# A change to a kernel

A Trainium2 kernel in raw Bass. Each change is traced through the code before it is run; then its result is given, and at the end why.

## The inputs

From the reference program:

~~~python
kernel_name = 'mk_adaln_ffn_d1_seqx_r4_611d1b'
_drawn_inputs = setup_inputs
def setup_inputs(seed: int=0):
    np.random.seed(seed)
    _w = jnp.asarray
    def _rec_inputs():
        import jax
        import jax.numpy as jnp
        _rk = jax.random.key(seed)
        x = -7.109e-05 + 0.9999 * jax.random.normal(jax.random.fold_in(_rk, 1), (64, 64, 1024), jnp.float32)
        _lenS = 64 - jax.random.randint(jax.random.fold_in(_rk, 7), (64,), 0, max(1, 64 // 4) + 1, jnp.int32)
        _lenS2 = 64 - jax.random.randint(jax.random.fold_in(_rk, 8), (64,), 0, max(1, 64 // 4) + 1, jnp.int32)
        itok_B_0_15 = jax.random.randint(jax.random.fold_in(_rk, 11), (64,), 0, 16, jnp.int32)
        return (x, itok_B_0_15)
    x, itok_B_0_15 = _rec_inputs()
    def _L0_cond_setup():
        import jax, jax.numpy as jnp
        import numpy as np
        NUM_CONDITIONS = 16
        IN_CH = 64
        OUT_CH = 64
        B = 64
        T = 1024
        key = jax.random.key(seed)
        k_x, k_w, k_c = jax.random.split(key, 3)
        x = jax.random.normal(k_x, (B, IN_CH, T), dtype=jnp.float32)
        bound = float(np.sqrt(6.0 / IN_CH))
        weights = jax.random.uniform(k_w, (NUM_CONDITIONS, IN_CH, OUT_CH), dtype=jnp.float32, minval=-bound, maxval=bound)
        condition = jax.random.randint(k_c, (B,), 0, NUM_CONDITIONS, dtype=jnp.int64)
        return {'x': x, 'weights': weights, 'condition': condition}
    _L0_cond_all = _L0_cond_setup()
    _L0_cond_in = {k: v for k, v in _L0_cond_all.items() if k in ('weights',)}
    del _L0_cond_all
    def _L0_ffn_setup():
        import jax, jax.numpy as jnp
        import numpy as np
        TOP_K = 2
        key = jax.random.key(seed)
        k0, k1, k2 = jax.random.split(key, 3)
        B, S, D, H, E = (4, 512, 1024, 1024, 8)
        sc = 1.0 / np.sqrt(D).astype(np.float32)
        x = jax.random.normal(k0, (B, S, D), dtype=jnp.float32)
        W_gate = jax.random.normal(k1, (D, E), dtype=jnp.float32) * sc
        b_gate = jnp.zeros((E,), dtype=jnp.float32)
        W_e = jax.random.normal(k2, (E, D, H), dtype=jnp.float32) * sc
        b_e = jnp.zeros((E, H), dtype=jnp.float32)
        return {'x': x, 'W_gate': W_gate, 'b_gate': b_gate, 'W_e': W_e, 'b_e': b_e}
    _L0_ffn_all = _L0_ffn_setup()
    _L0_ffn_in = {k: v for k, v in _L0_ffn_all.items() if k in ('W_gate', 'b_gate', 'W_e', 'b_e')}
    del _L0_ffn_all
    return {'x': x, 'itok_B_0_15': itok_B_0_15, 'L0_cond_weights': _L0_cond_in['weights'], 'L0_ffn_W_gate': _L0_ffn_in['W_gate'], 'L0_ffn_b_gate': _L0_ffn_in['b_gate'], 'L0_ffn_W_e': _L0_ffn_in['W_e'], 'L0_ffn_b_e': _L0_ffn_in['b_e']}
def setup_inputs(seed=0):
    import zlib
    import numpy as np
    out = dict(_drawn_inputs(seed))
    spreads = {'L0_ffn_b_gate': (0.0, 0.1), 'L0_ffn_b_e': (0.0, 0.1)}
    factors = {}
    for name, (base, spread) in spreads.items():
        noise = np.random.default_rng([zlib.crc32(name.encode()), seed]).standard_normal(out[name].shape)
        drawn = base * np.exp(spread * noise) if base else spread * noise
        out[name] = jnp.asarray(drawn.astype(out[name].dtype))
    for name, factor in factors.items():
        out[name] = (out[name] * factor).astype(out[name].dtype)
    return out
~~~

## The kernel

This version passes the check below. Parts that the changes do not touch are left out, as marked.

~~~python
from contextlib import ExitStack
import numpy as np
import concourse.bass as bass
from concourse import mybir
from concourse.alu_op_type import AluOpType as ALU
P = 128
F32, F32R, BF16 = mybir.dt.float32, mybir.dt.float32r, mybir.dt.bfloat16
I32, U32 = mybir.dt.int32, mybir.dt.uint32
ACTF = mybir.ActivationFunctionType
AX = mybir.AxisListType
BANK = 512
class Chain:
    def __init__(self, eng, sem):
        self.eng, self.sem, self.base, self.n = eng, sem, 0, 0
    def turn(self, base):
        self.base, self.n = base, 0
    def __call__(self, ins):
        self.n += 1
        ins.then_inc(self.sem, 1)
        self.eng.wait_ge(self.sem, self.base + self.n)
def build(nc, x, itok, cond_w, gate_w, gate_b, exp_w, exp_b, out, y_dram, table):
    B, C, D = x.shape
    NCOND = cond_w.shape[0]
    E, _, H = exp_w.shape
    TOK = B * C
    PAIR = P // C
    KD = D // P
    NH = H // BANK
    NTILE = TOK // P
    G = 4
    NG = NTILE // G
    STORED = 2
    TPE = TOK // P
    NT = 2 * TOK // P + E - 1
# ... lines 35 to 40 stand in the diff
    RAW = 4
# ... lines 42 to 47 stand in the diff
            return ctx.enter_context(nc.sbuf_tensor(name, shape, dt))
        def pb(ctx, name, shape, dt=F32):
            return ctx.enter_context(nc.psum_tensor(name, shape, dt))
        def sem(name):
            return both.enter_context(nc.semaphore(name))
        w_hi = sb(both, "w_hi", [P, 4 * HALF], F32R)
        w_lo = sb(both, "w_lo", [P, 4 * HALF], F32R)
# ... lines 55 to 63 stand in the diff
        filled = sb(both, "filled", [1, 1], I32)
        tile_c = sb(both, "tile_c", [1, NL], I32)
# ... lines 66 to 69 left out
        s_yg = [sem(f"s_yg{i}") for i in range(2)]
        s_tab = sem("s_tab")
        s_first = sem("s_first")
        s_sc = [sem(f"s_sc{i}") for i in range(2)]
        s_ixg = sem("s_ixg")
        s_copy = [sem(f"s_copy{i}") for i in range(2)]
        s_sp = sem("s_sp")
        s_step = sem("s_step")
        def load_chunk(sp, row, k):
            sp.dma_start(raw[:, k % RAW, :], w_rows[bass.ds(row, P), :]).then_inc(s_raw[k % RAW], 16)
        def copies(sp, first, last):
            for c in range(first, last + 1):
                if c >= 2:
                    sp.wait_ge(s_copy[c % 2], c // 2 * 16)
                at = slice((G - STORED) * P, G * P) if c == 0 else \
                    slice((c - 1) * G * P, ((c - 1) * G + G - STORED) * P)
                sp.dma_start(out[at, :], x_rows[at, :]).then_inc(s_copy[c % 2], 16)
        def split_hi(act, h, src=raw):
            for k in range(RAW):
                at = (h % 4) * HALF + k * H
                act.wait_ge(s_raw[k], h * 16 + 16)
                nc.scalar.copy(w_hi[:, bass.ds(at, H)], src[:, k, :]).then_inc(s_hi, 1)
        def split_lo(dve, h, src=raw):
            for k in range(RAW):
                at = (h % 4) * HALF + k * H
                dve.wait_ge(s_raw[k], h * 16 + 16)
                dve.wait_ge(s_hi, h * RAW + (k + 1))
# ... lines 97 to 108 stand in the diff
        with ExitStack() as ph:
            xs = rows
# ... lines 111 to 113 left out
            wg = sb(ph, "wg", [P, KD, E])
            wg2 = sb(ph, "wg2", [P, KD, 2 * E], F32R)
            stack = sb(ph, "stack", [2 * E, E])
            LT = sb(ph, "LT", [2 * E, G * P])
# ... lines 118 to 124 stand in the diff
            rev_i = sb(ph, "rev_i", [P, E], I32)
            rev = sb(ph, "rev", [P, E])
            it_i = sb(ph, "it_i", [1, NL], I32)
            it_f = sb(ph, "it_f", [1, NL])
            toks = sb(ph, "toks", [P, 2, G], U32)
# ... lines 130 to 133 left out
            w12 = sb(ph, "w12", [P, 2, G])
            oh = sb(ph, "oh", [P, 2, G, E])
            mask = sb(ph, "mask", [P, G, E], BF16)
            seen = sb(ph, "seen", [P, G + 1, E], BF16)
            picked = sb(ph, "picked", [P, 2, G, E])
            rank_f = sb(ph, "rank_f", [P, 2, G])
            rank = sb(ph, "rank", [P, 2, G], I32)
            rank_tile = sb(ph, "rank_tile", [P, 2, G], I32)
            rank_row = sb(ph, "rank_row", [P, 2, G], I32)
            col = sb(ph, "col", [P, 2, G])
# ... lines 144 to 154 left out
            psY = [pb(ph, f"psY{i}", [P, D]) for i in range(2)]
            psT = pb(ph, "psT", [P, KD, P])
# ... lines 157 to 159 left out
            def turned(w, g, s=None):
                at = w[:, bass.ds((g % 2) * (G * D) + 2 * HALF, G * D)].rearrange("p (k c) -> p k c", k=KD)
# ... lines 162 to 166 left out
            s_gw = sem("s_gw")
            s_fill = sem("s_fill")
# ... lines 169 to 174 left out
            s_yc = sem("s_yc")
# ... lines 176 to 191 left out
            with nc.Block() as block:
                @block.sync
                def _(sp):
                    def load(row, s):
                        sp.dma_start(xs[:, s, :], x_rows[bass.ds(row, P), :]).then_inc(s_xin[s], 16)
                    sp.dma_start(cond[:, :], itok).then_inc(s_cw, 16)
                    for i in range(PAIR):
                        sp.dma_start(cw[C * i:C * (i + 1), :, :],
                                     cond_w.rearrange("n c d -> c n d")).then_inc(s_cw, 16)
# ... lines 201 to 207 stand in the diff
                        sp.dma_start(out[bass.ds((g * G + s) * P, P), :], xs[:, s, :]).then_inc(s_xout[s], 16)
                    def turn(g, first=False):
                        for s in range(G):
                            if s < STORED and not first:
                                store(g, G - STORED + s)
                            sp.wait_ge(s_y, (g * G + s + 1) + G)
                            if s >= G - STORED and not first:
                                sp.wait_ge(s_xout[s], g * 16)
                            sp.sem_inc(s_sp, 1)
                            load(((g + 1) * G + s) * P, s)
                    turn(0, first=True)
                    with sp.Fori(1, NG - 1, 1) as g:
                        turn(g)
# ... lines 221 to 229 left out
                    for k in range(RAW):
                        sp.wait_ge(s_yout[k], 16 * NG)
                        sp.wait_ge(s_raw[k], 16)
# ... lines 233 to 239 stand in the diff
                @block.gpsimd
                def _(pool):
                    own = Chain(pool, s_clr)
                    own(nc.gpsimd.memset(ident[:, :], 0.0))
                    nc.gpsimd.memset(ones[:, :], 1.0)
                    own(nc.gpsimd.memset(ones_f[:, :], 1.0))
                    nc.gpsimd.affine_select(out=ident[:, :], in_=ident[:, :], compare_op=ALU.not_equal, fill=1.0,
                                            base=0, pattern=[[-1, P]], channel_multiplier=1)
                    own(nc.gpsimd.affine_select(out=before[:, :], in_=ones_f[:, :], compare_op=ALU.is_gt, fill=0.0,
                                                base=0, pattern=[[1, P]], channel_multiplier=-1))
# ... lines 250 to 261 stand in the diff
                        pool.sem_inc(s_step, 1)
                        for r in range(2):
                            for s in range(G):
                                pool.indirect_dma_start(
                                    out=table, out_offset=bass.IndirectOffsetOnAxis(ap=adr[:, p, r, s:s + 1], axis=0),
                                    in_=toks[:, p, s:s + 1], in_offset=None).then_inc(s_sc[p], 16)
                                if between is not None and (r, s) == (1, 1):
                                    between()
# ... lines 270 to 276 stand in the diff
                    pool.dma_start(y_dram[TOK:TOK + P, :], zero).then_inc(s_spare, 16)
                    turn(1, 1, 1)
                    pool.dma_start(out[TOK:TOK + P, :], zero).then_inc(s_spare, 16)
                    with pool.Fori(1, NG // 2 - 1, 1) as i:
                        turn(i * 2, 0, i)
# ... lines 282 to 288 stand in the diff
                        for s in range(G):
                            pool.wait_ge(s_yout[s], 16 * NG)
                        pool.wait_ge(s_spare, 32)
# ... lines 292 to 298 stand in the diff
                    pool.sem_inc(s_early, 1)
                @block.tensor
                def _(pe):
                    pe.sem_inc(s_y, G)
                    pe.sem_inc(s_g, 2)
                    def product(g, s):
# ... lines 305 to 307 left out
                        pe.wait_ge(s_yc, n + 1)
                        for h in range(D // BANK):
                            last = nc.tensor.matmul(psY[s % 2][:, h * BANK:(h + 1) * BANK], bd[:, s, :],
                                                    xs[:, s, h * BANK:(h + 1) * BANK], start=True, stop=True)
                        last.then_inc(s_y, 1)
                    def transposes(g, s):
                        n = g * G + s
                        pe.wait_ge(s_yc, n + 3)
                        for k in range(KD):
                            if k % (KD // 2) == 0:
                                pe.wait_ge(s_tc, n * 2 + (k // (KD // 2) + 1))
                            last = nc.tensor.transpose(psT[:, k, :], ys[:, s, k * P:(k + 1) * P], ident[:, :])
                            if k % (KD // 2) == KD // 2 - 1:
                                last.then_inc(s_t, 1)
                    def gate(g, part):
# ... lines 323 to 325 left out
                        for k in range(part * (KD // 2), (part + 1) * (KD // 2)):
                            nc.tensor.matmul(psG[0:2 * E, :], wg2[:, k, :], turned(w_hi, g)[:, k, :],
                                             start=(k == 0), stop=False, skip_group_check=True)
                            last = nc.tensor.matmul(psG[0:E, :], wg2[:, k, 0:E], turned(w_lo, g)[:, k, :],
                                                    start=False, stop=(k == KD - 1), skip_group_check=True)
                        if part == 1:
                            last.then_inc(s_g, 1)
                    def unstack(g):
                        pe.wait_ge(s_LT, g + 2)
                        pe.wait_ge(s_rr, g + 1)
                        for s in range(G):
                            at = sums_at.start + s * E
                            last = nc.tensor.matmul(psR[:, at:at + E], LT[:, s * P:(s + 1) * P], stack[:, :],
                                                    start=True, stop=True)
                        last.then_inc(s_u, 1)
# ... lines 341 to 347 left out
                    def turn(g, first=False, second=False, last=False):
                        for s in range(G):
                            if not (last and s >= G - 2):
                                product(g + (s + 2) // G, (s + 2) % G)
                            if not (last and s == G - 1):
                                transposes(g + (s + 1) // G, (s + 1) % G)
                            if s in (0, 1) and not first:
                                gate(g - 1, s)
                            if s == 0 and not (first or second):
                                ranks(g - 2)
                            if s == 2 and not first:
                                unstack(g - 1)
                    pe.wait_ge(s_const, 1)
                    def warm_up(n):
                        for _ in range(n):
                            nc.tensor.matmul(psY[0][:, 0:P], ones[:, :], before[:, :], start=True, stop=True)
# ... lines 364 to 368 left out
                    turn(0, first=True)
                    turn(1, second=True)
                    with pe.Fori(2, NG - 1, 1) as g:
                        turn(g)
                    turn(NG - 1, last=True)
                    gate(NG - 1, 0)
                    gate(NG - 1, 1)
                    ranks(NG - 2)
# ... lines 377 to 388 stand in the diff
                    act.wait_ge(s_bd0, 2)
                    regs = [act.alloc_register(f"cond{i}") for i in range(G * PAIR)]
                    def conditions(g):
                        act.load(regs, cond[0:1, bass.ds(g * (G * PAIR), G * PAIR)])
                    def diagonal(s):
                        for i in range(PAIR):
                            c = act.snap(regs[s * PAIR + i], min_val=0, max_val=NCOND - 1)
                            rows = slice(C * i, C * (i + 1))
                            nc.scalar.copy(bd[rows, s, C * i:C * (i + 1)],
                                           cw[rows, bass.ds(c, 1), :].rearrange("p o c -> p (o c)")).then_inc(s_bd, 1)
                    def high(g, s):
                        n = g * G + s
                        act.wait_ge(s_g, g + 1)
                        for b in range(2):
                            act.wait_ge(s_t, n * 2 + (b + 1))
                            ks = slice(b * (KD // 2), (b + 1) * (KD // 2))
                            nc.scalar.copy(turned(w_hi, g, s)[:, ks, :], psT[:, ks, :]).then_inc(s_thi, 1)
                    def logits_out(g):
                        act.wait_ge(s_g, g + 3)
                        nc.scalar.copy(LT[:, :], psG[0:2 * E, :]).then_inc(s_LT, 1)
                    def turn(g, first=False, last=False):
                        if not last:
                            conditions(g + 1)
                        for s in range(G):
                            n = g * G + s
# ... lines 414 to 420 stand in the diff
                            act.dma_start(y_dram[bass.ds(n * P, P), :], ys[:, s, :]).then_inc(s_yout[s], 16)
                            if s == G - 1 and not first:
                                logits_out(g - 1)
                            if not last:
                                diagonal(s)
# ... lines 426 to 428 left out
                    turn(0, first=True)
                    with act.Fori(1, NG - 1, 1) as g:
                        turn(g)
                    turn(NG - 1, last=True)
# ... lines 433 to 436 left out
                    act.wait_ge(s_scd, NG)
# ... lines 438 to 447 stand in the diff
                @block.vector
                def _(dve):
# ... lines 450 to 453 left out
                    dve.sem_inc(s_tc, 2)
                    dve.sem_inc(s_rr, 1)
                    own(V.memset(seen[:, :, :], 0.0))
# ... lines 457 to 463 stand in the diff
                    own(V.tensor_tensor(wg2[:, :, E:2 * E], wg[:, :, :], wg2[:, :, 0:E], ALU.subtract))
                    own(V.tensor_tensor(stack[:, :], ident[0:2 * E, 0:E], ident[0:2 * E, E:2 * E], ALU.add))
                    dve.sem_inc(s_gw2, 1)
                    def low(g, s):
                        n = g * G + s
                        dve.wait_ge(s_g, g + 1)
                        for b in range(2):
                            ks = slice(b * (KD // 2), (b + 1) * (KD // 2))
                            dve.wait_ge(s_thi, n * 2 + (b + 1))
                            V.tensor_tensor(turned(w_lo, g, s)[:, ks, :], psT[:, ks, :],
                                            turned(w_hi, g, s)[:, ks, :], ALU.subtract).then_inc(s_tc, 1)
                    def logits(g):
                        dve.wait_ge(s_u, g + 1)
                        V.tensor_tensor(L[:, :, :], psR[:, sums_at].rearrange("p (g e) -> p g e", e=E),
                                        gb[:, :].unsqueeze(1).to_broadcast(GE), ALU.add).then_inc(s_L, 1)
                    def choose(g, r):
# ... lines 480 to 489 left out
                        if r == 0:
                            own(V.scalar_tensor_tensor(L2[:, :, :], oh[:, 0, :, :], -3.0e38, L[:, :, :],
                                                       ALU.mult, ALU.add))
                    def masks():
                        own(V.tensor_tensor(mask[:, :, :], oh[:, 0, :, :], oh[:, 1, :, :], ALU.add))
                        own(V.tensor_copy(seen[:, 0, :], seen[:, G, :]))
                        for s in range(G):
                            own(V.tensor_tensor(seen[:, s + 1, :], seen[:, s, :], mask[:, s, :], ALU.add))
                        dve.sem_inc(s_mask, 1)
                    def slots(g, last=False):
                        dve.wait_ge(s_rank, g + 1)
                        if last:
                            own(V.tensor_copy(filled[:, :], psR[0:1, 0:1]))
                        own(V.tensor_tensor(picked[:, :, :, :], oh[:, :, :, :],
                                            psR[:, ranks_at].rearrange("p (g e) -> p g e", e=E).unsqueeze(1)
                                            .to_broadcast([P, 2, G, E]), ALU.mult))
# ... lines 506 to 518 stand in the diff
                        low(g, 1)
                        if not second:
                            slots(g - 2)
                        low(g, 2)
                        low(g, 3)
                        logits(g - 1)
                        choose(g - 1, 0)
                        if not last:
                            low(g + 1, 0)
                        choose(g - 1, 1)
                        masks()
                        if last:
                            slots(g - 1)
# ... lines 532 to 559 left out
                    base = prefix[:, side, E - 1:2 * E]
                    V.tensor_copy(tiles_n[:, :], base[:, E:E + 1])
                    own(V.tensor_scalar(jump[:, :], ntile[:, :], -1.0, TPE, ALU.mult, ALU.add))
                    SH = [1, NL, E - 1]
                    own(V.tensor_tensor(ge[:, :, :], it_f[:, :].unsqueeze(2).to_broadcast(SH),
                                        base[:, 1:E].unsqueeze(1).to_broadcast(SH), ALU.is_ge))
                    own(V.tensor_tensor(gej[:, :, :], ge[:, :, :], jump[:, 0:E - 1].unsqueeze(1).to_broadcast(SH),
                                        ALU.mult))
                    own(V.tensor_reduce(sums[:, 0, :], ge[:, :, :], AX.X, ALU.add))
                    own(V.tensor_reduce(sums[:, 1, :], gej[:, :, :], AX.X, ALU.add))
                    V.tensor_copy(tile_e[:, :], sums[:, 0, :])
                    V.tensor_tensor(tile_c[:, :], sums[:, 1, :], it_f[:, :], ALU.add)
# ... lines 572 to 588 stand in the diff
            s_mm = sem("s_mm")
            s_bo = sem("s_bo")
            s_out = sem("s_out")
            s_add = sem("s_add")
            def always(t, do):
                do()
            def guard(eng):
                n = eng.value_load(tiles_n[0:1, 0:1], min_val=SURE, max_val=NT)
                def there(t, do):
                    with eng.If(n > t):
                        do()
                return there
            with nc.Block() as block:
                @block.sync
                def _(sp):
                    def load_bias(e):
                        sp.wait_ge(s_split, e * KD + 1)
                        sp.sem_inc(s_sp, 1)
                        sp.dma_start(bias[:, bass.ds((e % 2) * H, H)],
                                     exp_b[bass.ds(e, 1), :].rearrange("o h -> (o h)").partition_broadcast(P)
                                     ).then_inc(s_bias, 16)
# ... lines 610 to 616 stand in the diff
                            sp.sem_inc(s_sp, 1)
                            load_chunk(sp, e * D + k * P, k)
# ... lines 619 to 621 left out
                def _(pool):
                    def regather(t, slot):
                        pool.wait_ge(s_tr, t - 1)
                        gather(pool, t, slot)
                    def scatter(t, slot, first=False):
# ... lines 627 to 640 stand in the diff
                        gather(pool, 1, 1)
                    regather(2, 0)
# ... lines 643 to 648 stand in the diff
                            t = i * 2 + (j + 1)
                            regather(t + 3, j)
                            scatter(t, (j + 1) % 2)
                    there = guard(pool)
                    FROM = SURE - 3
                    with pool.Fori(0, (NT - FROM) // 2, 1) as i:
                        for j in range(2):
                            t = i * 2 + (FROM + j)
                            there(t + 3, lambda: regather(t + 3, (FROM + 1 + j) % 2))
                            there(t, lambda: scatter(t, (FROM + j) % 2))
                    pool.wait_ge(s_add, pool.value_load(tiles_n[0:1, 0:1], min_val=SURE, max_val=NT) * 16)
                def split_to(eng, reg, target, body):
# ... lines 661 to 667 stand in the diff
                        e = eng.value_load(tile_e[0:1, bass.ds(v, 1)], min_val=0, max_val=E - 1)
                        split_to(eng, reg, eng.snap(e * 2 + 2), body)
                    def ahead(v):
                        t = eng.value_load(tile_s[0:1, bass.ds(v, 1)], min_val=0, max_val=2 * E)
# ... lines 672 to 681 stand in the diff
                    step(1, 1, always, first=True, ahead_too=False)
                    step(2, 0, always, first=True)
                    with eng.Fori(0, (SURE - 4) // 2, 1) as i:
                        for j in range(2):
                            step(i * 2 + (3 + j), (1 + j) % 2, always)
                    there = guard(eng)
                    FROM = SURE - 1
                    with eng.Fori(0, (NT - FROM) // 2, 1) as i:
                        for j in range(2):
                            step(i * 2 + (FROM + j), (FROM + j) % 2, there)
                    there(NT - 1, lambda: (needed(NT - 1), finish(NT - 1, (NT - 1) % 2, False)))
                    split_to(eng, reg, 2 * E, body)
# ... lines 694 to 706 stand in the diff
                        pe.wait_ge(s_alo, t + 3)
                        pe.wait_ge(s_split, e * KD + RAW)
                        pe.wait_ge(s_bo, t + 1)
                        for k in range(KD):
                            if k == RAW:
                                pe.wait_ge(s_split, (e + 1) * KD)
                            for a, ws in ((a_hi, (w_hi, w_lo)), (a_lo, (w_hi,))):
                                for w in ws:
                                    for h in range(NH):
                                        last = nc.tensor.matmul(
                                            psO[s][:, h * BANK:(h + 1) * BANK], a[:, s, k * P:(k + 1) * P],
                                            w[:, bass.ds(slot + (k * H + h * BANK), BANK)],
# ... lines 719 to 743 stand in the diff
                    tiles(act, "split_a", parts, finish, split_hi)
                @block.vector
# ... lines 746 to 755 stand in the diff
                        dve.wait_ge(s_bias, e * 16 + 16)
                        dve.wait_ge(s_mm, t + 3)
                        if not first:
# ... lines 759 to 765 stand in the diff
    import concourse.bacc as _bacc
    from concourse import mybir as _mybir
# ... lines 768 to 780 left out
    y_dram = nc.dram_tensor("y_rows", (tokens + P, features), F32).ap()
    table = nc.dram_tensor("slot_table", (experts * tokens, 1), U32).ap()
# ... lines 783 to 785 left out
~~~

## The check

Each version is built for the chip and then run in the instruction-level simulator with its race detector on. The run must end, and the outputs must be finite and agree with the reference within bounds. A version can fail by a data race, a semaphore race, a deadlock, NaN or inf, wrong values, a read of memory that it has not written, or a refusal by the build. The simulator fills memory that was never written with NaN and refuses most reads of bytes that still belong to an earlier tile.

## Change 1, to the kernel above

~~~diff
--- before.py
+++ after.py
@@ -35,6 +35,9 @@
     NL = NT + 3
     COLS = E * TPE
     ACOLS = COLS + TPE + E
+    Q = 4
+    R = P // Q
+    DQ = D // Q
     WARM = 40
     WARM_2 = 110
     LAND = 16 * 2 * G
@@ -42,6 +45,8 @@
     HALF = RAW * H
     SURE = 2 * TOK // P
     x_rows = x.rearrange("b c t -> (b c) t")
+    y_parts = y_dram.rearrange("n (q c) -> (n q) c", q=Q)
+    slots_at = table.rearrange("(i c) o -> i (c o)", i=R)
     w_rows = exp_w.rearrange("e (k p) h -> (e k p) h", p=P)
     with ExitStack() as both:
         def sb(ctx, name, shape, dt=F32):
@@ -55,9 +60,10 @@
         ys = sb(both, "ys", [P, G, D])
         raw = sb(both, "raw", [P, RAW, H])
         rows = sb(both, "rows", [P, G, D])
-        idx_g = sb(both, "idx_g", [P, 2], U32)
+        idx_g = sb(both, "idx_g", [P, 2, Q], U32)
+        part_q = sb(both, "part_q", [P, Q], U32)
         ident = sb(both, "ident", [P, P])
-        idx_all = sb(both, "idx_all", [P, ACOLS], U32)
+        idx_all = sb(both, "idx_all", [P, ACOLS, Q], U32)
         tile_e = sb(both, "tile_e", [1, NL], I32)
         tile_s = sb(both, "tile_s", [1, NL], I32)
         tiles_n = sb(both, "tiles_n", [1, 1], I32)
@@ -97,12 +103,14 @@
                 nc.vector.tensor_tensor(w_lo[:, bass.ds(at, H)], src[:, k, :], w_hi[:, bass.ds(at, H)],
                                         ALU.subtract).then_inc(s_split, 1)
         def fetch(pool, slot):
-            pool.indirect_dma_start(
-                out=rows[:, slot, :], out_offset=None, in_=y_dram,
-                in_offset=bass.IndirectOffsetOnAxis(ap=idx_g[:, slot:slot + 1], axis=0)).then_inc(s_yg[slot], 16)
+            for a in range(Q):
+                pool.indirect_dma_start(
+                    out=rows[:, slot, a * DQ:(a + 1) * DQ], out_offset=None, in_=y_parts,
+                    in_offset=bass.IndirectOffsetOnAxis(ap=idx_g[:, slot, a:a + 1], axis=0)).then_inc(s_yg[slot], 16)
         def gather(pool, t, slot):
             c = pool.value_load(tile_c[0:1, bass.ds(t, 1)], min_val=0, max_val=ACOLS - 1)
-            nc.gpsimd.tensor_copy(idx_g[:, slot:slot + 1], idx_all[:, bass.ds(c, 1)]).then_inc(s_ixg, 1)
+            nc.gpsimd.tensor_tensor(idx_g[:, slot:slot + 1, :], idx_all[:, bass.ds(c, 1), :],
+                                    part_q[:, :].unsqueeze(1), ALU.add).then_inc(s_ixg, 1)
             pool.wait_ge(s_ixg, t + 1)
             pool.sem_inc(s_step, 1)
             fetch(pool, slot)
@@ -118,7 +126,8 @@
             gb = sb(ph, "gb", [P, E])
             zero = raw[:, 0, :]
             warm = sb(ph, "warm", [1, 2])
-            spare = raw[:, 1, 0:COLS].bitcast(U32)
+            spare = raw[0:R, 1, :].bitcast(U32)
+            first = sb(ph, "first", [P, 2, Q], U32)
             before = sb(ph, "before", [P, P], BF16)
             ones = sb(ph, "ones", [P, P], BF16)
             ones_f = sb(ph, "ones_f", [P, P])
@@ -201,7 +210,6 @@
                     for s in range(G):
                         load(s * P, s)
                         if s == 0:
-                            sp.dma_start(wg[:, :, :], gate_w.rearrange("(k p) e -> p k e", p=P)).then_inc(s_gw, 16)
                             sp.dma_start(gb[:, :], gate_b.partition_broadcast(P)).then_inc(s_gw, 16)
                     def store(g, s):
                         sp.wait_ge(s_xin[s], g * 16 + 16)
@@ -233,7 +241,9 @@
                         sp.dma_start(ys[:, k, :], w_rows[bass.ds((RAW + k) * P, P), :]).then_inc(s_raw[k], 16)
                     sp.wait_ge(s_early, 1)
                     sp.wait_ge(s_sc[1], NG // 2 * LAND)
-                    sp.dma_start(idx_all[:, 0:COLS], table.rearrange("(p c) o -> p (c o)", p=P)).then_inc(s_tab, 16)
+                    for q in range(Q):
+                        sp.dma_start(idx_all[q * R:(q + 1) * R, 0:COLS, :].rearrange("p c a -> p (c a)"),
+                                     slots_at).then_inc(s_tab, 16)
                     copies(sp, 2, 3)
                     for s in range(G - STORED, G):
                         sp.wait_ge(s_xout[s], 16 * (NG - 1))
@@ -250,12 +260,16 @@
                     nc.gpsimd.iota(rev_i[:, :], pattern=[[-1, E]], base=E, channel_multiplier=0)
                     own(nc.gpsimd.iota(it_i[:, :], pattern=[[1, NL]], base=0, channel_multiplier=0))
                     pool.sem_inc(s_const, 1)
-                    nc.gpsimd.iota(toks[:, :, :], pattern=[[G * P, 2], [P, G]], base=0, channel_multiplier=1)
-                    nc.gpsimd.iota(spare, pattern=[[0, COLS]], base=TOK, channel_multiplier=1)
-                    nc.gpsimd.iota(idx_all[:, :], pattern=[[0, ACOLS]], base=TOK, channel_multiplier=1)
+                    own(nc.gpsimd.iota(toks[:, :, :], pattern=[[Q * G * P, 2], [Q * P, G]], base=0, channel_multiplier=Q))
+                    own(nc.gpsimd.iota(spare, pattern=[[0, COLS], [Q * R, Q]], base=Q * TOK, channel_multiplier=Q))
+                    for q in range(Q):
+                        at = slice(q * R, (q + 1) * R)
+                        own(nc.gpsimd.iota(idx_all[at, COLS:ACOLS, :], pattern=[[0, ACOLS - COLS], [Q * R, Q]],
+                                           base=Q * TOK, channel_multiplier=Q))
+                        own(nc.gpsimd.iota(part_q[at, :], pattern=[[0, Q]], base=q, channel_multiplier=0))
                     own(nc.gpsimd.memset(zero, 0.0))
                     pool.sem_inc(s_scd, 2)
-                    pool.dma_start(table.rearrange("(p c) o -> p (c o)", p=P), spare).then_inc(s_fill, 16)
+                    pool.dma_start(slots_at, spare).then_inc(s_fill, 16)
                     pool.wait_ge(s_fill, 16)
                     def turn(g, p, pairs, between=None):
                         pool.wait_ge(s_adr, g + 1)
@@ -270,7 +284,7 @@
                         if pairs is not None:
                             pool.wait_ge(s_sc[1 - p], pairs * LAND)
                             pool.sem_inc(s_scd, 1)
-                            nc.gpsimd.tensor_scalar(toks[:, 1 - p, :], toks[:, 1 - p, :], 2 * G * P, None,
+                            nc.gpsimd.tensor_scalar(toks[:, 1 - p, :], toks[:, 1 - p, :], Q * 2 * G * P, None,
                                                     ALU.add).then_inc(s_tok, 1)
                             pool.wait_ge(s_tok, g)
                     turn(0, 0, None)
@@ -282,7 +296,7 @@
                         turn(i * 2 + 1, 1, i + 1)
                     turn(NG - 2, 0, NG // 2 - 1)
                     def early():
-                        pool.wait_ge(s_first, 16)
+                        pool.wait_ge(s_first, Q * 16)
                         pool.wait_ge(s_y, NTILE + G)
                         for s in range(G - STORED, G):
                             pool.wait_ge(s_xout[s], 16 * (NG - 1))
@@ -292,7 +306,11 @@
                         pool.sem_inc(s_step, 1)
                         n = pool.value_load(filled[0:1, 0:1], min_val=0, max_val=TOK)
                         with pool.If(n >= 2 * P):
-                            pool.sem_inc(s_ixg, 2)
+                            nc.gpsimd.tensor_tensor(idx_g[:, :, :], first[:, :, :],
+                                                    part_q[:, :].unsqueeze(1).to_broadcast([P, 2, Q]),
+                                                    ALU.add).then_inc(s_ixg, 2)
+                            pool.wait_ge(s_ixg, 2)
+                            pool.sem_inc(s_step, 1)
                             for slot in range(2):
                                 fetch(pool, slot)
                     turn(NG - 1, 1, None, between=early)
@@ -377,12 +395,17 @@
                     unstack(NG - 1)
                     ranks(NG - 1)
                     nc.tensor.matmul(psG[:, 0:E], ones[:, :], seen[:, G, :], start=True, stop=True).then_inc(s_cnt, 1)
-                    pe.wait_ge(s_first, 16)
+                    pe.wait_ge(s_first, Q * 16)
                     warm_up(WARM_2)
                 @block.scalar
                 def _(act):
                     act.sem_inc(s_yc, 2)
                     act.sem_inc(s_LT, 1)
+                    for kp in range(Q):
+                        for kh in range(2):
+                            act.dma_start(wg[kp * R:(kp + 1) * R, :, :].rearrange("p (q h) e -> p h q e", h=2)[:, kh],
+                                          gate_w.rearrange("(h k q j) e -> k h j q e", h=2, k=Q, q=Q)[kp][kh]
+                                          ).then_inc(s_gw, 16)
                     act.wait_ge(s_bd0, 1)
                     nc.scalar.activation(warm[:, :], warm[:, :], ACTF.Relu)
                     act.wait_ge(s_cw, 16 * (PAIR + 1))
@@ -414,7 +437,9 @@
                             act.wait_ge(s_y, n + 1 + G)
                             if not first:
                                 act.wait_ge(s_yout[s], g * 16)
-                            nc.scalar.copy(ys[:, s, :], psY[s % 2][:, :]).then_inc(s_yc, 1)
+                            nc.scalar.copy(ys[:, s, :].rearrange("p (q k j) -> p q k j", q=Q, k=KD),
+                                           psY[s % 2][:, :].rearrange("p (k q j) -> p q k j", q=Q, k=KD)
+                                           ).then_inc(s_yc, 1)
                             if not (first and s == 0):
                                 high(g - (s == 0), (s - 1) % G)
                             act.wait_ge(s_yc, n + 3)
@@ -438,10 +463,11 @@
                     act.wait_ge(s_adr, NG)
                     n = act.value_load(filled[0:1, 0:1], min_val=0, max_val=TOK)
                     with act.If(n >= 2 * P):
-                        act.dma_start(idx_g[:, :],
-                                      table.rearrange("(p c) o -> p (c o)", p=P)[:, 0:2]).then_inc(s_first, 16)
+                        for q in range(Q):
+                            act.dma_start(first[q * R:(q + 1) * R, :, :].rearrange("p c a -> p (c a)"),
+                                          slots_at[:, 0:2 * Q]).then_inc(s_first, 16)
                     with act.If(n < 2 * P):
-                        act.sem_inc(s_first, 16)
+                        act.sem_inc(s_first, Q * 16)
                     split_hi(act, 1, ys)
                     for s in range(G):
                         act.wait_ge(s_yout[s], 16 * NG)
@@ -457,7 +483,7 @@
                     dve.wait_ge(s_const, 1)
                     V.tensor_copy(it_f[:, :], it_i[:, :])
                     own(V.tensor_copy(rev[:, :], rev_i[:, :]))
-                    dve.wait_ge(s_gw, 32)
+                    dve.wait_ge(s_gw, (1 + 2 * Q) * 16)
                     GE = [P, G, E]
                     revb = rev[:, :].unsqueeze(1).to_broadcast(GE)
                     own(V.tensor_copy(wg2[:, :, 0:E], wg[:, :, :]))
@@ -506,13 +532,13 @@
                         dve.sem_inc(s_rr, 1)
                         own(V.tensor_reduce(rank_f[:, :, :], picked[:, :, :, :], AX.X, ALU.add))
                         own(V.tensor_copy(rank[:, :, :], rank_f[:, :, :]))
-                        V.tensor_scalar(rank_tile[:, :, :], rank[:, :, :], 7, None, ALU.logical_shift_right)
-                        V.tensor_scalar(rank_row[:, :, :], rank[:, :, :], P - 1, None, ALU.bitwise_and)
-                        own(V.tensor_scalar(col[:, :, :], w12[:, :, :], -TPE, E * TPE, ALU.mult, ALU.add))
+                        V.tensor_scalar(rank_tile[:, :, :], rank[:, :, :], 5, None, ALU.logical_shift_right)
+                        V.tensor_scalar(rank_row[:, :, :], rank[:, :, :], R - 1, None, ALU.bitwise_and)
+                        own(V.tensor_scalar(col[:, :, :], w12[:, :, :], -Q * TPE, Q * E * TPE, ALU.mult, ALU.add))
                         own(V.tensor_tensor(col[:, :, :], col[:, :, :], rank_tile[:, :, :], ALU.add))
                         dve.wait_ge(s_scd, g + 1)
                         own(V.scalar_tensor_tensor(adr[:, bass.ds(g % 2, 1), :, :].rearrange("p o r s -> p (o r) s"),
-                                                   rank_row[:, :, :], COLS, col[:, :, :],
+                                                   rank_row[:, :, :], Q * COLS, col[:, :, :],
                                                    ALU.mult, ALU.add))
                         dve.sem_inc(s_adr, 1)
                     def turn(g, second=False, last=False):
@@ -572,17 +598,19 @@
                     own(V.tensor_scalar(halves[:, :], sums[:, 0, :], 2.0, E, ALU.add, ALU.min))
                     own(V.tensor_scalar(tile_s[:, :], halves[:, :], 2.0, None, ALU.mult))
                     split_lo(dve, 0)
+                    split_lo(dve, 1, ys)
         with ExitStack() as ph:
             bias = sb(ph, "bias", [P, 2 * H])
-            yg = rows[:, 0:2, :]
             a_hi = sb(ph, "a_hi", [P, 2, D], F32R)
             a_lo = sb(ph, "a_lo", [P, 2, D], F32R)
             o_sb = rows[:, 2:4, :]
             idx_s = sb(ph, "idx_s", [P, 2], U32)
-            psT = [pb(ph, f"psT2{i}", [P, D]) for i in range(2)]
+            turned = ys[:, 0:2, :]
+            idx_row = sb(ph, "idx_row", [P, ACOLS], U32)
             psO = [pb(ph, f"psO{i}", [P, H]) for i in range(2)]
             s_bias = sem("s_bias")
             s_ixs = sem("s_ixs")
+            s_row = sem("s_row")
             s_tr = sem("s_tr")
             s_ahi = sem("s_ahi")
             s_alo = sem("s_alo")
@@ -610,7 +638,7 @@
                     load_bias(0)
                     copies(sp, 4, NG)
                     for s in range(2):
-                        sp.wait_ge(s_yg[s], 16)
+                        sp.wait_ge(s_yg[s], Q * 16)
                     with sp.Fori(1, E, 1) as e:
                         for k in range(KD):
                             sp.wait_ge(s_split, e * KD + (k - RAW + 1))
@@ -627,14 +655,14 @@
                         if not first:
                             pool.wait_ge(s_add, t * 16)
                         c = pool.value_load(tile_c[0:1, bass.ds(t, 1)], min_val=0, max_val=ACOLS - 1)
-                        nc.gpsimd.tensor_copy(idx_s[:, slot:slot + 1], idx_all[:, bass.ds(c, 1)]).then_inc(s_ixs, 1)
+                        nc.gpsimd.tensor_copy(idx_s[:, slot:slot + 1], idx_row[:, bass.ds(c, 1)]).then_inc(s_ixs, 1)
                         pool.wait_ge(s_ixs, t + 1)
                         pool.wait_ge(s_out, t + 1)
                         pool.sem_inc(s_step, 1)
                         pool.indirect_dma_start(
                             out=out, out_offset=bass.IndirectOffsetOnAxis(ap=idx_s[:, slot:slot + 1], axis=0),
                             in_=o_sb[:, slot, :], in_offset=None, compute_op=ALU.add).then_inc(s_add, 16)
-                    pool.wait_ge(s_tab, 16)
+                    pool.wait_ge(s_tab, Q * 16)
                     n = pool.value_load(filled[0:1, 0:1], min_val=0, max_val=TOK)
                     with pool.If(n < 2 * P):
                         gather(pool, 0, 0)
@@ -643,6 +671,7 @@
                     regather(3, 1)
                     for j in range(2):
                         pool.wait_ge(s_copy[j], (NG // 2 + 1 - j) * 16)
+                    pool.wait_ge(s_row, Q)
                     scatter(0, 0, first=True)
                     with pool.Fori(0, (SURE - 4) // 2, 1) as i:
                         for j in range(2):
@@ -661,7 +690,7 @@
                     with eng.While(lambda: eng.snap(reg) < target):
                         body(eng, eng.snap(reg))
                         eng.reg_add(reg, reg, 1)
-                def tiles(eng, name, parts, finish, body, begin=lambda: None):
+                def tiles(eng, name, parts, finish, body, begin=lambda: None, turn=None):
                     reg = eng.alloc_register(name)
                     eng.reg_mov(reg, 2)
                     def needed(v):
@@ -672,10 +701,16 @@
                         with eng.If(eng.snap(reg) < t):
                             body(eng, eng.snap(reg))
                             eng.reg_add(reg, reg, 1)
+                    if turn is not None:
+                        turn(0, 0)
                     parts(0, 0)
+                    if turn is not None:
+                        turn(1, 1)
                     begin()
                     def step(v, s, run, first=False, ahead_too=True):
                         run(v, lambda: parts(v, s))
+                        if turn is not None:
+                            run(v + 1, lambda: turn(v + 1, (s + 1) % 2))
                         run(v - 1, lambda: (needed(v - 1), finish(v - 1, (s + 1) % 2, first)))
                         if ahead_too:
                             run(v, lambda: ahead(v))
@@ -694,13 +729,6 @@
                 @block.tensor
                 def _(pe):
                     pe.sem_inc(s_mm, 2)
-                    def transposes(t, s):
-                        pe.wait_ge(s_yg[s], (t // 2) * 16 + 16)
-                        pe.wait_ge(s_alo, t + 1)
-                        for k in range(KD):
-                            last = nc.tensor.transpose(psT[s][:, k * P:(k + 1) * P], yg[:, s, k * P:(k + 1) * P],
-                                                       ident[:, :])
-                        last.then_inc(s_tr, 1)
                     def products(t, s):
                         e = pe.value_load(tile_e[0:1, bass.ds(t, 1)], min_val=0, max_val=E - 1)
                         slot = pe.snap((e % 2) * (2 * HALF))
@@ -719,25 +747,19 @@
                                             start=(k == 0 and a is a_hi and w is w_hi),
                                             stop=(k == KD - 1 and a is a_lo))
                         last.then_inc(s_mm, 1)
-                    def step(t, s, run):
-                        run(t + 1, lambda: transposes(t + 1, (s + 1) % 2))
-                        run(t, lambda: products(t, s))
-                    transposes(0, 0)
-                    with pe.Fori(0, (SURE - 2) // 2, 1) as i:
+                    with pe.Fori(0, SURE // 2, 1) as i:
                         for j in range(2):
-                            step(i * 2 + j, j, always)
+                            products(i * 2 + j, j)
                     there = guard(pe)
-                    FROM = SURE - 2
-                    with pe.Fori(0, (NT - 1 - FROM) // 2, 1) as i:
+                    with pe.Fori(0, (NT - SURE + 1) // 2, 1) as i:
                         for j in range(2):
-                            step(i * 2 + (FROM + j), (FROM + j) % 2, there)
-                    there(NT - 1, lambda: products(NT - 1, (NT - 1) % 2))
+                            there(i * 2 + (SURE + j), lambda: products(i * 2 + (SURE + j), j))
                 @block.scalar
                 def _(act):
                     def parts(t, s):
                         act.wait_ge(s_tr, t + 1)
                         act.wait_ge(s_mm, t + 1)
-                        nc.scalar.copy(a_hi[:, s, :], psT[s][:, :]).then_inc(s_ahi, 1)
+                        nc.scalar.copy(a_hi[:, s, :], turned[:, s, :]).then_inc(s_ahi, 1)
                     def finish(t, s, first):
                         act.wait_ge(s_bo, t + 3)
                         nc.scalar.activation(o_sb[:, s, :], o_sb[:, s, :], ACTF.Relu, scale=0.5).then_inc(s_out, 1)
@@ -746,10 +768,22 @@
                 def _(dve):
                     dve.sem_inc(s_alo, 2)
                     dve.sem_inc(s_bo, 2)
+                    def turn(t, s):
+                        dve.wait_ge(s_yg[s], (t // 2) * (Q * 16) + Q * 16)
+                        dve.wait_ge(s_alo, t + 1)
+                        nc.vector.transpose(turned[:, s, :].rearrange("p (k a i) -> p k a i", k=KD, a=Q),
+                                            rows[:, s, :].rearrange("p (a k j) -> p k a j", k=KD, a=Q)
+                                            ).then_inc(s_tr, 1)
+                    def rows_of():
+                        dve.wait_ge(s_tab, Q * 16)
+                        for q in range(Q):
+                            at = slice(q * R, (q + 1) * R)
+                            nc.vector.tensor_scalar(idx_row[at, :], idx_all[at, :, q], 2, None,
+                                                    ALU.logical_shift_right).then_inc(s_row, 1)
                     def parts(t, s):
                         dve.wait_ge(s_ahi, t + 1)
                         dve.wait_ge(s_mm, t + 1)
-                        nc.vector.tensor_tensor(a_lo[:, s, :], psT[s][:, :], a_hi[:, s, :],
+                        nc.vector.tensor_tensor(a_lo[:, s, :], turned[:, s, :], a_hi[:, s, :],
                                                 ALU.subtract).then_inc(s_alo, 1)
                     def finish(t, s, first):
                         e = dve.value_load(tile_e[0:1, bass.ds(t, 1)], min_val=0, max_val=E - 1)
@@ -759,7 +793,7 @@
                             dve.wait_ge(s_add, (t - 1) * 16)
                         nc.vector.tensor_tensor(o_sb[:, s, :], psO[s][:, :], bias[:, bass.ds((e % 2) * H, H)],
                                                 ALU.add).then_inc(s_bo, 1)
-                    tiles(dve, "split_v", parts, finish, split_lo, begin=lambda: split_lo(dve, 1, ys))
+                    tiles(dve, "split_v", parts, finish, split_lo, begin=rows_of, turn=turn)
 _INS = ["x", "itok_B_0_15", "L0_cond_weights", "L0_ffn_W_gate", "L0_ffn_b_gate", "L0_ffn_W_e", "L0_ffn_b_e"]
 def kernel(**inputs):
     import numpy as _np
~~~

### Trace

1. The hunks in order.
- Constants `Q = 4`, `R = 32`, `DQ = 256`, and views `y_parts` (quarter rows of `y_dram`) and `slots_at` (32 rows of the table).
- `idx_g` [P,2,Q], new `part_q` [P,Q], `idx_all` [P,ACOLS,Q].
- `fetch` issues four gathers on `s_yg[slot]`; `gather` adds `part_q`.
- `spare` moves to `raw[0:R,1,:]`; new `first` [P,2,Q].
- The `wg` load moves to act as eight DMAs; dve waits 144.
- The table is read by four DMAs on `s_tab`; iotas scale by Q.
- `early` adds into `idx_g` with `s_ixg` +2; `s_first` counts 64.
- The ys copy permutes columns; slot arithmetic uses shift 5 and R-1.
- `split_lo(dve, 1, ys)` moves into phase 1.
- Phase 2: transposes leave PE for `nc.vector.transpose` into `turned = ys[:, 0:2]`; `idx_row` and `s_row` appear; PE loops change.

2. Sizes: B·C = 64·64, so TOK=4096, D=1024, E=8, H=1024, KD=8, NH=2, TPE=32, NTILE=32, NG=8, NT=64+7=71, NL=74, COLS=256, ACOLS=256+32+8=296, SURE=64. `raw` row is 1024 words. `table` is (32768,1); `slots_at` uses i=32, so 1024 words per row, equal to COLS·Q. `spare` is [32,1024]. The sizes agree.

3. Slot mapping. Rank r in expert e: old address was row (r&127)·COLS + col. Now address = (r&31)·1024 + (Q·E·TPE − Q·TPE·w) + (r>>5). For column c = e·32 + r//128, a = (r>>5)&3, this is row r&31, word 4c+a. `idx_all[q*32+j, c, a]` then holds the token of slot rank 32a+j in tile c, replicated over q. fp32 products stay under 32768, exact. `Q*COLS`=1024 is the row stride, correct.

4. Values are Q·token. `toks` has pattern Q·G·P, Q·P, multiplier Q; step Q·2·G·P = 4096 per pair of turns. Spare: base Q·TOK + Q·(32a+j), giving Q·(TOK+32a+j): spare rows 4096..4223. `y_parts` has (4096+128)·4 rows, so the largest index 4·4223+3=16895 is in bounds. `part_q` has `[P,Q]` with value q for partition group q, so partition (q,j) fetches quarter q of token 32a+j into `rows[:, slot, a*256..]`. The iota over `at` starts at partition 0, 32, 64 and 96.

5. Column permutation. The ys copy writes ys position (q,k,j) from psY column (k,q,j), j=32. `p (k q j)` with q=4,k=8 leaves j=32. So quarter q of a y row holds features k·128+q·32+j at place k·32+j. Gathered: partition q·32+i, column a·256+k·32+j holds token 32a+i, feature k·128+q·32+j. DVE transposes 32×32 blocks: partition block q, input view (k,a,j), output (k,a,i). Out partition q·32+j, column k·128+a·32+i = token 32a+i, feature k·128+q·32+j. Partition q·32+j is feature k·128+partition. That is exactly the lhsT layout for expert weights with `(e k p)`. The phase-2 arithmetic holds, provided the 4-D view transposes block by block; each innermost run is 32, so element order in 32-element blocks is the same.

6. Does the permuted ys break phase 1? `transposes` puts ys columns k·128.. into `psT[:, k]`. Position k'·128+p' now reads as (q,k,j): q = k'//2, k = (k'%2)·4 + p'//32, j = p'%32. So chunk k', partition p' is feature ((k'%2)·4+p'//32)·128 + (k'//2)·32 + p'%32. `wg` must match: partition kp·32+j, chunk index (q h) = 2q+h, feature (h·4+kp)·128 + q·32+j. The act loads use gate_w `(h k q j)` with h=2,k=4,q=4, j=32: h·512+k·128+q·32+j. Same value. Destination view `p h q e [:, kh]` gives [32, q, e]; source `k h j q e`[kp][kh] gives [j,q,e]. Shapes agree. Who else reads y? Only fetch, and the output residual is from x. Closed.

7. `s_gw`: 8 loads plus gb = 9·16 = 144 = (1+8)·16. Mixed queues (SP and ACT) raise one semaphore and only the full total is awaited. The act loads write `wg` at the start, with no earlier reader printed. ACT instruction `act.wait_ge(s_bd0,1)` follows; no loop.

8. `spare` on `raw[0:32,1,:]`, `zero` on raw[:,0]: the `own` waits now follow each iota, so the fill DMA comes after completion. `raw[:,1]` is later loaded by `load_chunk`, in lines partly omitted, probably behind the fill as before. `s_clr` now counts more: `own` adds; does anyone else wait on `s_clr`? Printed lines show only the pool Chain; dve's Chain line is left out. `toks` once had its ordering from `own(memset)`; now each is waited.

9. `idx_all` reads: iota writes COLS..ACOLS for all q, table DMAs write 0..COLS on all 128 partitions through four DMAs. The old full iota WAW has gone. Iota and DMA ranges are disjoint. `s_tab` total 64; pool waits 64, `rows_of` on dve waits 64. Iota tail was written in phase 1, before the block ends. `idx_row[at,:]` = `idx_all[at,:,q]` >> 2: partition 32q+j, a=q gives token of slot 32q+j. Correct token for the output partition. The input to a scalar shift is U32 stride 4, one SBUF input; raw bits.

10. `early`: pool waits `s_first` 64, s_ixg. In the If, the tensor_tensor adds 2, wait s_ixg 2, fetches both slots. For n<256: gather(0) waits 1, gather(1) waits 2. In the taken case the increments total 2. Then regather(2): wait 3. Consistent. Does `first` reach pool? act DMA into `first`, s_first 16 each ×4. Does anything else wait `s_first`? PE 64. The tile choice `slots_at[:,0:2Q]` covers columns 0 and 1, with n≥256 meaning expert 0 fills both. `filled` = psR[0,0]: unchanged. The integer add of U32 with U32 on Pool is exact, per the Trainium skill's GPSIMD page; small values anyway.

11. `gather` shape: out `idx_g[:,slot:slot+1,:]` [P,1,4]; in1 `part_q.unsqueeze(1)` [P,1,4]. Fine. WAR of `idx_g` slot: `regather` waits `s_tr` ≥ t−1, where dve's transpose t−2 is complete, which required all 64 of `s_yg`. That closes the index reuse and the rows reuse too.

12. `s_yg`: `turn` waits (t//2)·64+64, all four gathers of tile t on one semaphore. Could gathers of t+2 count early? They start only after `s_tr` for t. Closed. SP waits `s_yg` ≥ 64 before reloading; what did this guard? Formerly 16, all first tiles landed. Load chunks go to `raw`, harmless.

13. `turned = ys[:,0:2]` against ys users: expert-1 chunks 4..7 live in `ys` until `split_hi(act,1,ys)` and `split_lo(dve,1,ys)` finish. Both are now in phase 1, and the block's end separates phases. Does split_lo(1) deadlock? It waits `s_raw[k]` ≥ 32, loaded after the line `sp.dma_start(ys...)`, and `s_hi` ≥ 4+k+1, raised by act after `s_first`-related code. Act's split_hi(1) does not wait on dve beyond `s_adr` NG. h=1 writes w at HALF: the phase-1 `turned` views start at 2·HALF, plus up to 2·4096 = the other two halves. Disjoint. Some of SP's wait lines for the ys load are omitted but precede either reader.14. Phase-2 pipeline on dve. `turn(t)` waits `s_alo` ≥ t+1 (starts at 2), so turn(0) and turn(1) pass, and turn(2) needs parts(0), whose own wait on `s_ahi` covers act's read of `turned`. `parts` on dve reads its own transpose's output; act waited `s_tr` before raising `s_ahi`, and dve waits `s_ahi`, so the read-after-write the DRAIN does not cover is ordered.

15. Does the new turn-ahead create a cycle? Step v asks for gather v+1. Pool issues it after scatter(v−3), which needs finish(v−3), done at step v−2. At v=3: gather 4 follows scatter(0), which needs `s_row` 4 (dve `begin`, before step 1), the copies and finish(0) from step 1. At v=2: gather 3 precedes scatter(0). No cycle. Gather 3 itself needs `s_tr` 2, raised by turn(1).

16. Bounds. Dve always-loop v=3..62 turns up to 63 < SURE. Guarded v=63..70, turn(71) only if n>71, never since n ≤ 71. PE: 32 trips give t=0..63, then (71−64+1)//2=4 trips give 64..71, the last guarded out; `tile_e` has 74 entries. `a_hi` reuse still waits `s_mm` ≥ t+1.

17. Space, phase 2 per partition: w 131072, ys/raw/rows 49152, `idx_all` 4736, `ident` 512, small ones about 1056, `bias`+`a_hi`+`a_lo` 24576, `idx_s` 32, `idx_row` 1184: 212320 bytes, against about 212,800. It fits by some 500 bytes, if the left-out lines 66–69 declare no sizeable buffer. Phase 1 adds small tables only, less than phase 2. PSUM use falls.

18. Remaining legality: `nc.vector.transpose` takes fp32 SBUF with three free dims, whole 32-wide blocks, both sides starting at partition 0. The Trainium skill's vector page gives 32×32 blocks to SBUF, which step 5 needs; it does not say how strided free dims are treated.

19. Weighing: no fault is established. The riskiest accesses are the block transpose into `turned` over former `ys`, closed by `split_lo(dve, 1, ys)` in phase 1 and by `dve.wait_ge(s_alo, t + 1)`, and the thin SBUF margin. The layout algebra agrees in both phases. The forecast is a pass, with a build refusal as the main leftover.

Verdict before the run: it passes the check (chance of passing: 80 in 100).

### Result

The version passed the check. It also gave the right result on a Trainium2 chip.

## Why change 1 passed

A near version failed with a data race:

~~~text
RaceCondition: Serialization hazard (Pool instruction with Q7 core 2 writing SBUF partitions 32-47 then Pool instruction with Q7 core 0 writing SBUF partitions 32-47): the earlier instruction is Pool instruction #13 and engine Pool is only synchronized with Pool instructions through #12 when the current instruction issues; two Q7 cores both reading, or both writing, the same 16 SBUF partitions at the same time can corrupt data and hang the Pool engine (seen on trn2 hardware). Make the Pool engine wait for the earlier instruction's completion before it issues the current one.
Earlier instruction:
[cut]
~~~

From that version to this one:

~~~diff
--- before.py
+++ after.py
@@ -261,11 +261,11 @@
                     own(nc.gpsimd.iota(it_i[:, :], pattern=[[1, NL]], base=0, channel_multiplier=0))
                     pool.sem_inc(s_const, 1)
-                    nc.gpsimd.iota(toks[:, :, :], pattern=[[Q * G * P, 2], [Q * P, G]], base=0, channel_multiplier=Q)
-                    nc.gpsimd.iota(spare, pattern=[[0, COLS], [Q * R, Q]], base=Q * TOK, channel_multiplier=Q)
+                    own(nc.gpsimd.iota(toks[:, :, :], pattern=[[Q * G * P, 2], [Q * P, G]], base=0, channel_multiplier=Q))
+                    own(nc.gpsimd.iota(spare, pattern=[[0, COLS], [Q * R, Q]], base=Q * TOK, channel_multiplier=Q))
                     for q in range(Q):
                         at = slice(q * R, (q + 1) * R)
-                        nc.gpsimd.iota(idx_all[at, COLS:ACOLS, :], pattern=[[0, ACOLS - COLS], [Q * R, Q]],
-                                       base=Q * TOK, channel_multiplier=Q)
-                        nc.gpsimd.iota(part_q[at, :], pattern=[[0, Q]], base=q, channel_multiplier=0)
+                        own(nc.gpsimd.iota(idx_all[at, COLS:ACOLS, :], pattern=[[0, ACOLS - COLS], [Q * R, Q]],
+                                           base=Q * TOK, channel_multiplier=Q))
+                        own(nc.gpsimd.iota(part_q[at, :], pattern=[[0, Q]], base=q, channel_multiplier=0))
                     own(nc.gpsimd.memset(zero, 0.0))
                     pool.sem_inc(s_scd, 2)
~~~

The place that could most easily have broken is the Pool preamble. `iota(toks[:, :, :], ...)` starts at partition 0, so Q7 core 2 writes partitions 32-47. The iota on `idx_all[at, COLS:ACOLS, :]` with q=1 starts at partition 32, so core 0 writes the same partitions. The bytes differ, but both cores write one group of 16.

The Trainium skill's GPSIMD page says that consecutive Pool instructions are no barrier between cores. The message adds the rule that decides the case: two cores writing the same 16 partitions at once can corrupt data and hang the engine. A wait on the earlier instruction's completion, or an explicit drain, separates them.

In this version `own(...)` wraps every one of these iotas. `Chain.__call__` attaches `then_inc` and then runs `self.eng.wait_ge(self.sem, self.base + self.n)`. The near version had them bare. Its message says Pool was synchronized through #12 when the current instruction issued; #13 is likely the `toks` iota, which follows the waited `it_i` iota. `spare` covers only partitions 0-31 and cannot be the earlier one.

The last waits also separate `part_q[96:128]` (cores 0 and 1) from the full-height `memset(zero, 0.0)` (cores 6 and 7 there). That pair was not run on its own.

The trace in hindsight. The forecast was right, but the deciding hazard was never posed. Step 4 listed iota starts "0, 32, 64 and 96" and step 8 saw the new `own` waits, yet credited them only with ordering the fill DMA and `toks`. Steps 3, 5 and 6 carry the layout argument, and their numbers recount correctly.

One statement is false: step 13 calls the chunks in `ys` "expert-1 chunks 4..7". The load reads `w_rows[bass.ds((RAW + k) * P, P), :]`, which are chunks 4..7 of expert 0, and `h = 1` in `split_hi` and `split_lo` is that expert's second half. The label does not change the step's conclusion. Steps 8 (`s_clr`, the reload of `raw`), 13 (some of the waits before the `ys` load) and 17 (lines 66–69, and the claim that phase 1 is smaller) rest on left-out lines.

The build settles that space suffices. The simulator and chip runs settle step 18's doubt that the strided `nc.vector.transpose` gives the needed blocks for this input.

To carry over. When a change splits a Pool compute instruction into partition ranges starting at 32, 64 or 96, count the Q7 cores from each start and check for a completion wait or an explicit drain between it and any other Pool instruction, adjacent or not, whose different core reads or writes the same 16 partitions (both reading, or both writing), even if the bytes are disjoint.
